# A change to a kernel

A Trainium2 kernel in raw Bass. Each change is traced through the code before it is run; then its result is given, and at the end why.

## The inputs

From the reference program:

~~~python
kernel_name = 'mk_macaron_d1_jaxref_r8_9a9d88'
~~~

The reference program's inputs, by name, type and shape:

~~~text
L0_attn_X: float32 [16, 256, 256]
L0_attn_Wq: float32 [256, 512]
L0_attn_Wk: float32 [256, 256]
L0_attn_Wv: float32 [256, 256]
L0_attn_Wo: float32 [512, 256]
L0_ffn_w_norm: float32 [256]
L0_ffn_w_router: float32 [256, 32]
L0_ffn_w_gate: float32 [32, 256, 176]
L0_ffn_w_up: float32 [32, 256, 176]
L0_ffn_w_down: float32 [32, 176, 256]
L0_ffn_sw_gate: float32 [256, 704]
L0_ffn_sw_up: float32 [256, 704]
L0_ffn_sw_down: float32 [704, 256]
L0_ffn_w_shared_gate: float32 [256, 1]
~~~

## The kernel

This version passes the check below. Parts that the changes do not touch are left out, as marked.

~~~python
from contextlib import ExitStack
import numpy as np
import concourse.bass as bass
from concourse import mybir
P = 128
F32 = mybir.dt.float32
F32R = mybir.dt.float32r
BF16 = mybir.dt.bfloat16
I32 = mybir.dt.int32
U32 = mybir.dt.uint32
ALU = mybir.AluOpType
ACT = mybir.ActivationFunctionType
AX = mybir.AxisListType
SEQS, SEQ, C = 16, 256, 256
T = SEQS * SEQ
KC = C // P
HEADS, KV_HEADS, HD = 16, 8, 32
REP = HEADS // KV_HEADS
E, TOPK, FE = 32, 4, 176
# ... lines 20 to 22 left out
BLK = 512
NB = T // BLK
TJ = BLK // P
MT = 6
LAST = FS - 5 * P
GU = 2 * MT - 1
# ... lines 29 to 33 left out
QK_SCALE = 256.0 ** -0.5
# ... lines 35 to 44 stand in the diff
def split_matmul(nc, out, w_hi, w_lo, x_hi, x_lo, first, last):
    nc.tensor.matmul(out, w_hi, x_hi, start=first, stop=False)
    nc.tensor.matmul(out, w_lo, x_hi, start=False, stop=False)
    return nc.tensor.matmul(out, w_hi, x_lo, start=False, stop=last)
def setup(nc, m, ins):
    ctx = ExitStack()
    with ctx:
# ... lines 52 to 97 left out
        with nc.Block() as block:
            @block.sync
            def _(sp):
# ... lines 101 to 118 left out
                for dst, src in loads:
                    sp.dma_start(dst, src, allow_slow_non_contiguous=True).then_inc(loaded, 16)
# ... lines 121 to 165 left out
def route_and_shared(nc, m, tag, src, acc, table):
    ctx = ExitStack()
    with ctx:
# ... lines 169 to 172 left out
        def sem(name):
            return ctx.enter_context(nc.semaphore(f"{name}_{tag}"))
# ... lines 175 to 220 left out
        marks = sem("marks")
# ... lines 222 to 227 left out
        z_stored = [sem("z_stored0"), sem("z_stored1")]
        zT_ready = sem("zT_ready")
# ... lines 230 to 240 left out
        scattered = [sem("scattered0"), sem("scattered1")]
        gu_ready = sem("gu_ready")
        silu_ready = sem("silu_ready")
        prod_ready = sem("prod_ready")
        a_hi_ready = sem("a_hi_ready")
        a_lo_ready = sem("a_lo_ready")
# ... lines 247 to 252 stand in the diff
        @block.sync
        def _(sp):
# ... lines 255 to 275 stand in the diff
            for q in range(2):
                sp.wait_ge(z_stored[q], 16 * (NB // 2))
# ... lines 278 to 284 stand in the diff
                wait_apart(pool, entry_ready, b + 1, pool_marks)
                for n in range(TJ * TOPK):
# ... lines 287 to 289 left out
                    ).then_inc(scattered[q], 16)
            last_slot = pool.to_reg(E * CAP - 1)
            roots(0, 0)
            roots(1, 1)
            scatter(0, 0)
# ... lines 295 to 301 stand in the diff
                pool.wait_ge(scattered[q], 16 * TJ * TOPK * (NB // 2))
        @block.tensor
        def _(pe):
            def transposes(b, q):
                pe.wait_ge(z_ready, TJ * (b + 1))
                at_least(pe, lo_ready, KC * b)
                for k in range(KC):
                    for j in range(TJ):
                        last = nc.tensor.transpose(zT[k][:, j * P:(j + 1) * P], z[:, q, j, k * P:(k + 1) * P], m.ident[:])
                    last.then_inc(zT_ready, 1)
            def router(b, q):
                pe.wait_ge(lo_ready, KC * (b + 1))
                at_least(pe, pos_used, b)
                for j in range(TJ):
                    for k in range(KC):
                        at = slice(j * P, (j + 1) * P)
                        last = split_matmul(nc, logits[:, j, :], x_hi[:, q, k, at], x_lo[:, q, k, at],
                                            m.router_hi[:, k, :], m.router_lo[:, k, :], k == 0, k == KC - 1)
                last.then_inc(logits_ready, 1)
            def positions(b):
                pe.wait_ge(mask_ready, b + 1)
                for j in range(TJ):
# ... lines 324 to 326 left out
                    last = nc.tensor.matmul(pos[:, j, :], m.ones_b[:], seen[:], start=False, stop=True)
# ... lines 328 to 347 stand in the diff
                                        m.down_hi[rows_, mt, :], m.down_lo[rows_, mt, :], mt == 0, mt == MT - 1)
                last.then_inc(down_ready, 1)
            def slot_of(b, q, ahead):
                for c in range(GU):
                    gate_up(b, q, c)
                    if ahead and c == 3:
                        transposes(b + 1, 1 - q)
                    if ahead and c == 6:
                        router(b + 1, 1 - q)
                for j in range(TJ):
# ... lines 358 to 363 stand in the diff
            with pe.Fori(0, NB // 2 - 1) as i:
                for q in range(2):
                    slot_of(i * 2 + q, q, True)
            slot_of(NB - 2, 0, True)
# ... lines 368 to 397 stand in the diff
                act.wait_ge(top_ready, b + 1)
                at_least(act, entry_ready, b)
# ... lines 400 to 408 stand in the diff
                    a_hi_part(b, mt - 1)
                    if ahead and mt == 1:
                        x_hi_parts(b + 1, 1 - q)
# ... lines 412 to 425 stand in the diff
            class Chain:
                start = 0
            def step(ins, apart=False):
                ins.then_inc(stat, 1)
                count[0] += 1
                if apart:
                    wait_apart(dve, stat, Chain.start + count[0], marks)
                else:
                    dve.wait_ge(stat, Chain.start + count[0])
            def statistics(b, q, n):
# ... lines 436 to 443 left out
                step(dve.tensor_scalar(var_in[:, q, 0, :], var, LN_EPS, None, ALU.add))
# ... lines 445 to 457 stand in the diff
                                             op0=ALU.mult, op1=ALU.add).then_inc(base_ready, 1)
# ... lines 459 to 479 left out
            def masks(b):
# ... lines 481 to 483 left out
                step(dve.tensor_tensor(
                    chosen[:], m.iota_e[:].unsqueeze(1).to_broadcast([P, TJ * TOPK, E]),
                    top_f[:].rearrange("p j k -> p (j k)").unsqueeze(2).to_broadcast([P, TJ * TOPK, E]), ALU.is_equal))
# ... lines 487 to 493 stand in the diff
                    dve.tensor_tensor(seen[:], seen[:], mask_sum[:], ALU.add)
                dve.tensor_scalar(past[:], pos, float(CAP), NO_SLOT, ALU.is_ge, ALU.mult)
                step(dve.scalar_tensor_tensor(out=place[:], in0=pos, scalar=float(E),
                                              in1=m.iota_e[:].unsqueeze(1).to_broadcast([P, TJ, E]), op0=ALU.mult,
                                              op1=ALU.add))
                step(dve.tensor_tensor(place_all[:], place[:], past[:], ALU.add))
# ... lines 500 to 506 stand in the diff
                dve.tensor_copy(entry[:, q, :, 0], m.tok_f[:, m.turn, :])
# ... lines 508 to 515 left out
                dve.tensor_scalar(m.tok_f[:, m.turn, :], m.tok_f[:, m.turn, :], float(BLK), None, ALU.add
# ... lines 517 to 525 stand in the diff
                else:
# ... lines 527 to 545 stand in the diff
                    a_lo_part(b, mt - 1)
                    if ahead and mt == 1:
# ... lines 548 to 552 left out
                a_lo_part(b, MT - 1)
# ... lines 554 to 580 stand in the diff
        def sb(name, shape, dt):
# ... lines 582 to 584 left out
        def sem(name):
            return ctx.enter_context(nc.semaphore(f"{name}_{tag}"))
        PAIRS = E // 2
        AHEAD = 2
# ... lines 589 to 604 left out
        cur_ready = sem("cur_ready")
        gathered = [sem("gathered0"), sem("gathered1")]
        xT_ready = sem("xT_ready")
        xT_copied = sem("xT_copied")
        gu_done = sem("gu_done")
        silu_done = sem("silu_done")
        prod_done = sem("prod_done")
        prodT_ready = sem("prodT_ready")
        prodT_copied = sem("prodT_copied")
        y_ready = sem("y_ready")
        y_scaled = sem("y_scaled")
        added = sem("added")
        marks = sem("marks")
        block = ctx.enter_context(nc.Block())
        @block.sync
        def _(sp):
# ... lines 621 to 630 left out
            sp.dma_start(slots[:], table.rearrange("(c e) w -> c e w", e=E)).then_inc(table_loaded, 16)
            for q in range(AHEAD):
# ... lines 633 to 649 stand in the diff
                        out=rows[:, q, s, :], out_offset=None, in_=m.z_rows,
                        in_offset=bass.IndirectOffsetOnAxis(ap=cur[:, q, s, 0:1], axis=0),
                        bounds_check=last_row, oob_is_err=False).then_inc(gathered[q], 16)
# ... lines 653 to 660 stand in the diff
                        bounds_check=last_row, oob_is_err=True).then_inc(added, 16)
# ... lines 662 to 665 left out
            with pool.Fori(0, PAIRS // AHEAD - 1) as i:
                for q in range(AHEAD):
                    add(i, q)
                    pool.wait_ge(added, i * (32 * AHEAD) + 32 * (q + 1))
                    fetch(i + 1, q, False)
            for q in range(AHEAD):
                add(PAIRS // AHEAD - 1, q)
# ... lines 673 to 741 stand in the diff
    with ctx:
# ... lines 743 to 746 left out
        def sem(name):
            return ctx.enter_context(nc.semaphore(f"{name}_at"))
        QT = SEQ // P
        GROUPS = 2
# ... lines 751 to 756 stand in the diff
        a = sb("a", [P, QT, C], F32)
# ... lines 758 to 774 left out
        y_hi = sb("y_hi", [P, GROUPS, W], F32R)
        y_lo = sb("y_lo", [P, GROUPS, W], F32R)
        scores = psum("scores", [P, JH, W])
        pv = psum("pv", [P, W])
        den = psum("den", [P, W])
        pj = [psum(f"pj{n}", [P, 2, SEQ]) for n in range(2)]
# ... lines 781 to 784 left out
        marks = sem("marks")
# ... lines 786 to 793 left out
        turned_ready = sem("turned_ready")
# ... lines 795 to 798 left out
        v_copied = sem("v_copied")
# ... lines 800 to 805 left out
        y_ready = sem("y_ready")
        y_hi_ready = sem("y_hi_ready")
        y_lo_ready = sem("y_lo_ready")
        out_ready = sem("out_ready")
        x2_ready = sem("x2_ready")
# ... lines 811 to 814 left out
        def _(sp):
            def load_norm(b, q):
                at_least(sp, a_ready, b - 1)
                sp.dma_start(xn[:, q], seq_rows(src, b)).then_inc(xn_loaded[q], 16)
            def load_residual(b, q, n):
                at_least(sp, stored[q], 16 * n)
                sp.dma_start(xr[:, q], seq_rows(src, b)).then_inc(xr_loaded[q], 16)
            def store(b, q):
                sp.wait_ge(x2_ready, b + 1)
# ... lines 824 to 836 stand in the diff
        @block.tensor
# ... lines 838 to 855 stand in the diff
                            chunk = 2 * ((n - 1) % PIECES) + c
                            last = split_matmul(nc, bank[:, c, :], m.qk_hi[:, k, chunk, :], m.qk_lo[:, k, chunk, :],
                                                aT_hi[:, k, :], aT_lo[:, k, :], k == 0, k == KC - 1)
                        else:
                            at = slice(c * P, (c + 1) * P)
                            last = split_matmul(nc, bank[:, c, :], aT_hi[:, k, at], aT_lo[:, k, at],
                                                m.v_hi[:, k, :], m.v_lo[:, k, :], k == 0, k == KC - 1)
                last.then_inc(piece_ready, 1)
            def score_unit(b, q, u):
                g, t = u // QT, u % QT
                at_least(pe, capped_ready, b * UNITS + u)
                if u == 0:
                    pe.wait_ge(qk_lo_ready, b * PIECES + PIECES)
                keys = slice(t * P, (t + 1) * P)
                n = REP * (SEQ - t * P)
                for k_part, q_part in ((qk_hi, qk_hi), (qk_lo, qk_hi), (qk_hi, qk_lo)):
                    for j in range(JH):
                        r = slice(j * HD, (j + 1) * HD)
                        last = nc.tensor.matmul(
# ... lines 875 to 877 left out
                last.then_inc(scores_ready, 1)
            def weighted_values(b, q, u):
                g, t = u // QT, u % QT
                pe.wait_ge(probs_ready, b * UNITS + u + 1)
# ... lines 882 to 932 stand in the diff
                act.wait_ge(aT_ready, b + 1)
                at_least(act, piece_ready, 4 * b)
                nc.scalar.copy(aT_hi[:], pj[0][:]).then_inc(aT_hi_ready, 1)
            def qk_hi_part(b, q, n):
                act.wait_ge(roped_ready, b * PIECES + n + 1)
                at_least(act, scores_ready, UNITS * (b - 1))
                c = 2 * ((n - 1) % PIECES)
                nc.scalar.copy(qk_hi[:, q, c:c + 2, :], roped[:, n]).then_inc(qk_hi_ready, 1)
# ... lines 941 to 947 stand in the diff
                at_least(act, exp_ready, b * UNITS + max(u - 1, 0))
                nc.scalar.activation(capped[:, u % 2, :, 0:n], scores[:, :, 0:n], ACT.Tanh,
                                     scale=QK_SCALE / SOFTCAP).then_inc(capped_ready, 1)
            def exponential(b, u):
                act.wait_ge(capped_ready, b * UNITS + u + 1)
                at_least(act, pv_done, b * UNITS + max(u - 1, 0))
                n = REP * (SEQ - u % QT * P)
                nc.scalar.activation(probs[:, u % 2, :, 0:n], capped[:, u % 2, :, 0:n], ACT.Exp,
                                     scale=SOFTCAP).then_inc(exp_ready, 1)
            def y_hi_part(b, g):
# ... lines 958 to 992 stand in the diff
                pool.wait_ge(var_ready, b + 1)
                pool.tensor_tensor(rstd[:], var_in[:], m.neg_half[:, 0, 0:QT], ALU.pow).then_inc(rstd_ready, 1)
            def rope(b, n):
                pool.wait_ge(turned_ready, b * PIECES + n + 1)
                at_least(pool, qk_lo_ready, b * PIECES + (n + 1 - PIECES))
                sin = m.sin[:].unsqueeze(1).to_broadcast([P, 2, SEQ])
                pool.tensor_tensor(by_sin[:, n], turned[:, n], sin, ALU.mult).then_inc(sin_done, 1)
                pool.wait_ge(sin_done, b * PIECES + n + 1)
                pool.tensor_tensor(roped[:, n], by_cos[:, n], by_sin[:, n], ALU.add).then_inc(roped_ready, 1)
            def causal(b, u):
                wait_apart(pool, exp_ready, b * UNITS + u + 1, pool_marks)
                n = REP * (SEQ - u % QT * P)
# ... lines 1005 to 1035 stand in the diff
                ins.then_inc(stat, 1)
                wait_apart(dve, stat, b * 2 + 1, marks)
                for t in range(QT):
                    ins = dve.bn_aggr(moments[:, t, :], stats[:, t, :])
# ... lines 1040 to 1045 stand in the diff
                    ins = dve.tensor_scalar(a[:, t, :], xn[:, q, t, :], moments[:, t, 0:1], rstd[:, t:t + 1],
                                            ALU.subtract, ALU.mult)
                ins.then_inc(a_ready, 1)
            def aT_lo_part(b):
                dve.wait_ge(aT_hi_ready, b + 1)
                dve.tensor_tensor(aT_lo[:], pj[0][:], aT_hi[:].bitcast(F32), ALU.subtract).then_inc(aT_lo_ready, 1)
            def turn(b, n):
# ... lines 1053 to 1059 stand in the diff
                dve.wait_ge(qk_hi_ready, b * PIECES + n + 1)
                c = 2 * ((n - 1) % PIECES)
                dve.tensor_tensor(qk_lo[:, q, c:c + 2, :], roped[:, n], qk_hi[:, q, c:c + 2, :].bitcast(F32),
                                  ALU.subtract).then_inc(qk_lo_ready, 1)
            def divide(b, g):
                dve.wait_ge(pv_done, b * UNITS + QT * (g + 1))
                dve.reciprocal(inv_den[:], den[:]).then_inc(inv_ready, 1)
                dve.wait_ge(inv_ready, b * GROUPS + g + 1)
                at_least(dve, y_hi_ready, b * GROUPS + g)
                dve.tensor_tensor(y[:], pv[:], inv_den[:], ALU.mult).then_inc(y_ready, 1)
            def y_lo_part(b, g):
                dve.wait_ge(y_hi_ready, b * GROUPS + g + 1)
                dve.tensor_tensor(y_lo[:, g, :], y[:], y_hi[:, g, :].bitcast(F32), ALU.subtract).then_inc(y_lo_ready, 1)
# ... lines 1073 to 1108 stand in the diff
    with ctx:
# ... lines 1110 to 1121 left out
        m.o_hi = sb("o_hi", [P, 4, C], F32R)
# ... lines 1123 to 1127 left out
        m.before = sb("before", [P, P], BF16)
# ... lines 1129 to 1140 left out
        m.turn = 0
# ... lines 1142 to 1151 left out
        m.turn = 1
# ... lines 1153 to 1177 left out
~~~

## The check

Each version is built for the chip and then run in the instruction-level simulator with its race detector on. The run must end, and the outputs must be finite and agree with the reference within bounds. A version can fail by a data race, a semaphore race, a deadlock, NaN or inf, wrong values, a read of memory that it has not written, or a refusal by the build. The simulator fills memory that was never written with NaN and refuses most reads of bytes that still belong to an earlier tile. The race detector takes semaphore waits and drains, with what follows from them, as order. Queue order serves between TensorE's matmuls and transposes, except in the row-tile case below; on another engine it does not order a compute instruction's write after an earlier compute instruction's read, whatever the distance. It also counts as data races, when nothing orders them, two engines on one PSUM bank and 32-partition quadrant, reads included; two matmuls from different row tiles of one tiling mode into one bank and quadrant; and two Pool instructions in which different Q7 cores both read or both write the same 16 partitions, the cores being counted from each operand's start partition. A wait on an engine's compute instruction covers its earlier compute instructions. Most reads of SBUF or PSUM bytes last written under another tensor's name are refused, padding included.

## Change 1, to the kernel above

~~~diff
--- before.py
+++ after.py
@@ -35,10 +35,14 @@
 FD = FE // 2
 class Memory:
     pass
-def at_least(engine, sem, value):
+CREDIT = 1
+def at_least(engine, sem, value, credit=0):
     if isinstance(value, int) and value <= 0:
         return
-    engine.wait_ge(sem, value)
+    engine.wait_ge(sem, value + credit)
+def give_credit(engine, *sems):
+    for sem in sems:
+        engine.sem_inc(sem, CREDIT)
 def wait_apart(engine, sem, value, marks):
     engine.wait_ge(sem, value)
     engine.sem_inc(marks, 1)
@@ -247,6 +251,7 @@
         down_ready = sem("down_ready")
         out_ready = sem("out_ready")
         out_stored = [sem("out_stored0"), sem("out_stored1")]
+        base_free = sem("base_free")
         def rows(b):
             return bass.ds(b * BLK, BLK)
         block = ctx.enter_context(nc.Block())
@@ -255,21 +260,29 @@
             def load(b, q):
                 at_least(sp, base_ready, TJ * (b - 1))
                 sp.dma_start(x[:, q], src[rows(b), :].rearrange("(j p) c -> p j c", p=P)).then_inc(x_loaded[q], 16)
+            def z_has_been_stored(q, n):
+                sp.wait_ge(z_stored[q], 16 * n)
+            def free_base(q, n):
+                sp.wait_ge(out_stored[q], 16 * n)
+                sp.sem_inc(base_free, 1)
             def store_z(b, q):
                 sp.wait_ge(z_ready, TJ * (b + 1))
                 sp.dma_start(m.z_rows[rows(b), :].rearrange("(j p) c -> p j c", p=P), z[:, q]).then_inc(z_stored[q], 16)
             def store_out(b, q):
-                sp.wait_ge(out_ready, TJ * (b + 1))
+                sp.wait_ge(out_ready, CREDIT + TJ * (b + 1))
                 sp.dma_start(acc[rows(b), :].rearrange("(j p) c -> p j c", p=P), base[:, q]).then_inc(out_stored[q], 16)
+            give_credit(sp, base_free)
             load(0, 0)
             load(1, 1)
             store_z(0, 0)
             with sp.Fori(0, NB // 2 - 1) as i:
                 for q in range(2):
                     b = i * 2 + q
+                    z_has_been_stored(q, i + 1)
                     load(b + 2, q)
                     store_z(b + 1, 1 - q)
                     store_out(b, q)
+                    free_base(q, i + 1)
             store_z(NB - 1, 1)
             store_out(NB - 2, 0)
             store_out(NB - 1, 1)
@@ -278,7 +291,8 @@
                 sp.wait_ge(out_stored[q], 16 * (NB // 2))
         @block.gpsimd
         def _(pool):
-            def roots(b, q):
+            def roots(b, q, n=0):
+                at_least(pool, scattered[q], 16 * TJ * TOPK * n)
                 pool.wait_ge(vars_ready, b + 1)
                 pool.tensor_tensor(rstd[:, q], var_in[:, q], m.neg_half[:], ALU.pow).then_inc(rstd_ready, 1)
             def scatter(b, q):
@@ -295,7 +309,7 @@
             with pool.Fori(0, NB // 2 - 1) as i:
                 for q in range(2):
                     b = i * 2 + q
-                    roots(b + 2, q)
+                    roots(b + 2, q, i + 1)
                     scatter(b + 1, 1 - q)
             scatter(NB - 1, 1)
             for q in range(2):
@@ -328,20 +342,20 @@
                 last.then_inc(pos_ready, 1)
             def gate_up(b, q, c):
                 if c < 3:
-                    at_least(pe, prod_ready, MT * b)
+                    at_least(pe, prod_ready, MT * b, CREDIT)
                 elif c % 2:
                     pe.wait_ge(silu_ready, b * MT + (c - 3) // 2 + 1)
                 else:
-                    pe.wait_ge(prod_ready, b * MT + (c - 3) // 2 + 1)
+                    pe.wait_ge(prod_ready, CREDIT + b * MT + (c - 3) // 2 + 1)
                 for k in range(KC):
                     last = split_matmul(nc, gu[c % 3][:], m.gu_hi[:, k, c, :], m.gu_lo[:, k, c, :],
                                         x_hi[:, q, k, :], x_lo[:, q, k, :], k == 0, k == KC - 1)
                 last.then_inc(gu_ready, 1)
             def down_proj(b, j):
-                at_least(pe, out_ready, TJ * b)
+                at_least(pe, out_ready, TJ * b, CREDIT)
                 for mt in range(MT):
                     if j == 0:
-                        pe.wait_ge(a_lo_ready, b * MT + mt + 1)
+                        pe.wait_ge(a_lo_ready, CREDIT + b * MT + mt + 1)
                     rows_ = slice(0, P if mt < MT - 1 else LAST)
                     at = slice(j * P, (j + 1) * P)
                     last = split_matmul(nc, down[j // 2][:, j % 2, :], a_hi[rows_, mt, at], a_lo[rows_, mt, at],
@@ -358,6 +372,7 @@
                     down_proj(b, j)
                     if ahead and j == 1:
                         positions(b + 1)
+            give_credit(pe, zT_ready, gu_ready, down_ready)
             transposes(0, 0)
             router(0, 0)
             positions(0)
@@ -368,30 +383,29 @@
             slot_of(NB - 1, 1, False)
         @block.scalar
         def _(act):
-            def scale_z(b, q, n):
+            def scale_z(b, q):
                 for j in range(TJ):
                     act.wait_ge(h_ready, b * TJ + j + 1)
                     if j == 0:
-                        at_least(act, zT_ready, KC * (b - 1))
-                        at_least(act, z_stored[q], 16 * n)
+                        at_least(act, zT_ready, KC * (b - 1), CREDIT)
                     nc.scalar.activation(z[:, q, j, :], h[:, j, :], ACT.Copy, scale=rstd[:, q, 1, j:j + 1]).then_inc(z_ready, 1)
             def x_hi_parts(b, q):
                 for k in range(KC):
-                    act.wait_ge(zT_ready, b * KC + k + 1)
+                    act.wait_ge(zT_ready, CREDIT + b * KC + k + 1)
                     if k == 0:
-                        at_least(act, gu_ready, GU * (b - 1))
+                        at_least(act, gu_ready, GU * (b - 1), CREDIT)
                     nc.scalar.activation(x_hi[:, q, k, :], zT[k][:], ACT.Copy, scale=m.w_norm[:, k:k + 1]).then_inc(hi_ready, 1)
             def silu_of(b, mt):
-                act.wait_ge(gu_ready, b * GU + 2 * mt + 1)
-                at_least(act, prod_ready, b * MT + max(mt - 1, 0))
+                act.wait_ge(gu_ready, CREDIT + b * GU + 2 * mt + 1)
+                at_least(act, prod_ready, b * MT + max(mt - 1, 0), CREDIT)
                 c = 2 * mt
                 if mt < MT - 1:
                     nc.scalar.activation(silu[:, mt % 2, :], gu[c % 3][:], ACT.Silu).then_inc(silu_ready, 1)
                 else:
                     nc.scalar.activation(silu[LAST:P, mt % 2, :], gu[c % 3][0:LAST, :], ACT.Silu).then_inc(silu_ready, 1)
             def a_hi_part(b, mt):
-                act.wait_ge(prod_ready, b * MT + mt + 1)
-                at_least(act, down_ready, TJ * b)
+                act.wait_ge(prod_ready, CREDIT + b * MT + mt + 1)
+                at_least(act, down_ready, TJ * b, CREDIT)
                 r = slice(0, P if mt < MT - 1 else LAST)
                 nc.scalar.copy(a_hi[r, mt, :], act_gu[r, mt % 2, :]).then_inc(a_hi_ready, 1)
             def exponentials(b):
@@ -400,9 +414,9 @@
                 nc.scalar.activation(exps[:], d[:], ACT.Exp).then_inc(exps_ready, 1)
                 nc.scalar.activation(exp_top[:], top[:], ACT.Exp).then_inc(exps_ready, 1)
                 nc.scalar.activation(exp_gate[:], gate_in[:], ACT.Exp, scale=-1.0).then_inc(exps_ready, 1)
-            def slot_of(b, q, ahead, n_next):
-                if ahead:
-                    scale_z(b + 1, 1 - q, n_next)
+            def slot_of(b, q, ahead):
+                if ahead:
+                    scale_z(b + 1, 1 - q)
                 silu_of(b, 0)
                 for mt in range(1, MT):
                     silu_of(b, mt)
@@ -412,14 +426,15 @@
                 a_hi_part(b, MT - 1)
                 if ahead:
                     exponentials(b + 1)
-            scale_z(0, 0, 0)
+            give_credit(act, a_hi_ready)
+            scale_z(0, 0)
             x_hi_parts(0, 0)
             exponentials(0)
             with act.Fori(0, NB // 2 - 1) as i:
-                slot_of(i * 2, 0, True, i)
-                slot_of(i * 2 + 1, 1, True, i + 1)
-            slot_of(NB - 2, 0, True, NB // 2 - 1)
-            slot_of(NB - 1, 1, False, 0)
+                for q in range(2):
+                    slot_of(i * 2 + q, q, True)
+            slot_of(NB - 2, 0, True)
+            slot_of(NB - 1, 1, False)
         @block.vector
         def _(dve):
             count = [0]
@@ -445,13 +460,13 @@
                 step(dve.reciprocal(var_in[:, q, 1, :], var_in[:, q, 0, :]))
                 step(dve.tensor_tensor(var_in[:, q, 1, :], var_in[:, q, 1, :], var, ALU.mult))
                 dve.tensor_scalar(var_in[:, q, 1, :], var_in[:, q, 1, :], RMS_EPS, None, ALU.add).then_inc(vars_ready, 1)
-            def normalise(b, q, n):
+            def normalise(b, q):
                 dve.wait_ge(rstd_ready, b + 1)
                 at_least(dve, z_ready, TJ * b)
                 for j in range(TJ):
                     dve.tensor_scalar(h[:, j, :], x[:, q, j, :], moments[:, q, j, 0:1], rstd[:, q, 0, j:j + 1],
                                       ALU.subtract, ALU.mult).then_inc(h_ready, 1)
-                at_least(dve, out_stored[q], 16 * n)
+                at_least(dve, base_free, b - 1, CREDIT)
                 dve.wait_ge(h_ready, TJ * (b + 1))
                 for j in range(TJ):
                     dve.scalar_tensor_tensor(out=base[:, q, j, :], in0=h[:, j, :], scalar=0.5, in1=x[:, q, j, :],
@@ -487,7 +502,7 @@
                 with nc.allow_low_precision(reason="zeros and ones"):
                     dve.tensor_reduce(mask[:], chosen[:].rearrange("p (j k) e -> p j e k", k=TOPK), AX.X,
                                       ALU.add).then_inc(mask_ready, 1)
-            def entries(b, q, n):
+            def entries(b, q):
                 dve.wait_ge(pos_ready, b + 1)
                 step(dve.tensor_reduce(mask_sum[:], mask[:].rearrange("p j e -> p e j"), AX.X, ALU.add))
                 with nc.allow_low_precision(reason="integers up to 32"):
@@ -500,7 +515,6 @@
                 step(dve.tensor_tensor(
                     picked[:].rearrange("p (j k) e -> p j k e", k=TOPK), chosen[:].rearrange("p (j k) e -> p j k e", k=TOPK),
                     place_all[:].unsqueeze(2).to_broadcast([P, TJ, TOPK, E]), ALU.mult))
-                at_least(dve, scattered[q], 16 * TJ * TOPK * n)
                 at_least(dve, entry_ready, b)
                 step(dve.tensor_reduce(slot_f[:], picked[:], AX.X, ALU.add))
                 dve.tensor_copy(slot[:, q, :], slot_f[:])
@@ -517,9 +531,9 @@
                                   ).then_inc(entry_ready, 1)
             def product(b, mt):
                 dve.wait_ge(silu_ready, b * MT + mt + 1)
-                dve.wait_ge(gu_ready, b * GU + min(2 * mt + 2, GU))
-                at_least(dve, a_hi_ready, b * MT + max(mt - 1, 0))
-                at_least(dve, a_lo_ready, b * MT + max(mt - 1, 0))
+                dve.wait_ge(gu_ready, CREDIT + b * GU + min(2 * mt + 2, GU))
+                at_least(dve, a_hi_ready, b * MT + max(mt - 1, 0), CREDIT)
+                at_least(dve, a_lo_ready, b * MT + max(mt - 1, 0), CREDIT)
                 if mt < MT - 1:
                     dve.tensor_tensor(act_gu[:, mt % 2, :], silu[:, mt % 2, :], gu[(2 * mt + 1) % 3][:],
                                       ALU.mult).then_inc(prod_ready, 1)
@@ -527,19 +541,19 @@
                     dve.tensor_tensor(act_gu[0:LAST, mt % 2, :], silu[LAST:P, mt % 2, :], gu[(2 * mt) % 3][LAST:P, :],
                                       ALU.mult).then_inc(prod_ready, 1)
             def a_lo_part(b, mt):
-                dve.wait_ge(a_hi_ready, b * MT + mt + 1)
+                dve.wait_ge(a_hi_ready, CREDIT + b * MT + mt + 1)
                 r = slice(0, P if mt < MT - 1 else LAST)
                 dve.tensor_tensor(a_lo[r, mt, :], act_gu[r, mt % 2, :], a_hi[r, mt, :].bitcast(F32),
                                   ALU.subtract).then_inc(a_lo_ready, 1)
             def outputs(b, q):
                 for j in range(TJ):
-                    dve.wait_ge(down_ready, b * TJ + j // 2 * 2 + 2)
+                    dve.wait_ge(down_ready, CREDIT + b * TJ + j // 2 * 2 + 2)
                     dve.scalar_tensor_tensor(out=base[:, q, j, :], in0=down[j // 2][:, j % 2, :],
                                              scalar=half_gate[:, q, j:j + 1], in1=base[:, q, j, :], op0=ALU.mult,
                                              op1=ALU.add).then_inc(out_ready, 1)
-            def slot_of(b, q, ahead, further, n_next, n_after):
-                if ahead:
-                    normalise(b + 1, 1 - q, n_next)
+            def slot_of(b, q, ahead, further, n_after):
+                if ahead:
+                    normalise(b + 1, 1 - q)
                 product(b, 0)
                 for mt in range(1, MT):
                     product(b, mt)
@@ -554,27 +568,28 @@
                 if further:
                     statistics(b + 2, q, n_after)
                 if ahead:
-                    entries(b + 1, 1 - q, n_next)
+                    entries(b + 1, 1 - q)
                 outputs(b, q)
+            give_credit(dve, prod_ready, out_ready, a_lo_ready)
             step(dve.memset(seen[:], 0.0))
             statistics(0, 0, 0)
-            normalise(0, 0, 0)
+            normalise(0, 0)
             statistics(1, 1, 0)
             x_lo_parts(0, 0)
             top_experts(0)
             masks(0)
-            entries(0, 0, 0)
+            entries(0, 0)
             head, count[0] = count[0], 0
             steps = 5 + 3 + 2 + 8
             with dve.Fori(0, NB // 2 - 1) as i:
                 for q in range(2):
                     Chain.start = i * (2 * steps) + (head + q * steps)
                     count[0] = 0
-                    slot_of(i * 2 + q, q, True, True, i if q == 0 else i + 1, i + 1)
+                    slot_of(i * 2 + q, q, True, True, i + 1)
                     assert count[0] == steps, count
             Chain.start, count[0] = head + (NB - 2) * steps, 0
-            slot_of(NB - 2, 0, True, False, NB // 2 - 1, 0)
-            slot_of(NB - 1, 1, False, False, 0, 0)
+            slot_of(NB - 2, 0, True, False, 0)
+            slot_of(NB - 1, 1, False, False, 0)
 def experts(nc, m, tag, acc, table, ins):
     ctx = ExitStack()
     with ctx:
@@ -633,17 +648,17 @@
                 load(0, q)
             with sp.Fori(1, PAIRS // AHEAD) as i:
                 for q in range(AHEAD):
-                    sp.wait_ge(y_ready, i * (2 * AHEAD) + (2 * q + 2 - 2 * AHEAD))
+                    sp.wait_ge(y_ready, CREDIT + i * (2 * AHEAD) + (2 * q + 2 - 2 * AHEAD))
                     load(i, q)
         @block.gpsimd
         def _(pool):
             def fetch(i, q, first):
                 pair = i * AHEAD + q
                 if not first:
-                    pool.wait_ge(y_scaled, pair * 2 - 2 * AHEAD + 2)
+                    pool.wait_ge(y_scaled, CREDIT + pair * 2 - 2 * AHEAD + 2)
                 pool.tensor_copy(cur[:, q], slots[:, bass.ds(pair * 2, 2), :]).then_inc(cur_ready, 1)
                 if not first:
-                    pool.wait_ge(xT_ready, pair * 2 - 2 * AHEAD + 2)
+                    pool.wait_ge(xT_ready, CREDIT + pair * 2 - 2 * AHEAD + 2)
                 wait_apart(pool, cur_ready, pair + 1, marks)
                 for s in range(2):
                     pool.indirect_dma_start(
@@ -653,8 +668,9 @@
             def add(i, q):
                 for s in range(2):
                     n = i * (2 * AHEAD) + (2 * q + s)
-                    at_least(pool, added, n * 16)
-                    wait_apart(pool, y_scaled, n + 1, marks)
+                    if s or isinstance(n, int):
+                        at_least(pool, added, n * 16)
+                    wait_apart(pool, y_scaled, CREDIT + n + 1, marks)
                     pool.indirect_dma_start(
                         out=acc, out_offset=bass.IndirectOffsetOnAxis(ap=cur[:, q, s, 0:1], axis=0),
                         in_=y[:, q, s, :], in_offset=None, compute_op=ALU.add,
@@ -673,69 +689,72 @@
             pool.wait_ge(added, 16 * E)
         @block.tensor
         def _(pe):
+            give_credit(pe, xT_ready, gu_done, prodT_ready, y_ready)
             with pe.Fori(0, PAIRS // AHEAD) as i:
                 for q in range(AHEAD):
                     n0 = i * (2 * AHEAD) + 2 * q
                     pe.wait_ge(gathered[q], i * 32 + 32)
-                    pe.wait_ge(xT_copied, n0)
+                    pe.wait_ge(xT_copied, CREDIT + n0)
                     for s in range(2):
                         for k in range(KC):
                             last = nc.tensor.transpose(xT_ps[s][:, k, :], rows[:, q, s, k * P:(k + 1) * P], m.ident[:])
                         last.then_inc(xT_ready, 1)
                     pe.wait_ge(w_loaded[q], i * 96 + 96)
-                    pe.wait_ge(prod_done, n0)
+                    pe.wait_ge(prod_done, CREDIT + n0)
                     for s in range(2):
-                        pe.wait_ge(xT_copied, n0 + (s + 1))
+                        pe.wait_ge(xT_copied, CREDIT + n0 + (s + 1))
                         for k in range(KC):
                             last = nc.tensor.matmul(gu_ps[s][:].rearrange("p a f -> p (a f)"), xT[:, s, k, :],
                                                     w_gu[:, q, s, k, :, :].rearrange("p a f -> p (a f)"),
                                                     start=k == 0, stop=k == KC - 1)
                         last.then_inc(gu_done, 1)
                     for s in range(2):
-                        pe.wait_ge(prod_done, n0 + (s + 1))
-                        pe.wait_ge(prodT_copied, n0)
+                        pe.wait_ge(prod_done, CREDIT + n0 + (s + 1))
+                        pe.wait_ge(prodT_copied, CREDIT + n0)
                         for k in range(2):
                             last = nc.tensor.transpose(prodT_ps[s][0:FD, k, :], prod[:, s, k * FD:(k + 1) * FD], m.ident[:])
                         last.then_inc(prodT_ready, 1)
                     for s in range(2):
-                        pe.wait_ge(prodT_copied, n0 + (s + 1))
-                        pe.wait_ge(y_scaled, n0)
+                        pe.wait_ge(prodT_copied, CREDIT + n0 + (s + 1))
+                        pe.wait_ge(y_scaled, CREDIT + n0)
                         for k in range(2):
                             last = nc.tensor.matmul(y_ps[s][:], prodT[:, s, k, :], w_down[:, q, s, k, :], start=k == 0,
                                                     stop=k == 1)
                         last.then_inc(y_ready, 1)
         @block.scalar
         def _(act):
+            give_credit(act, y_scaled)
             with act.Fori(0, PAIRS // AHEAD) as i:
                 for q in range(AHEAD):
                     n0 = i * (2 * AHEAD) + 2 * q
                     for s in range(2):
-                        act.wait_ge(gu_done, n0 + (s + 1))
-                        act.wait_ge(prod_done, n0)
+                        act.wait_ge(gu_done, CREDIT + n0 + (s + 1))
+                        act.wait_ge(prod_done, CREDIT + n0)
                         nc.scalar.activation(silu[:, s, :], gu_ps[s][:, 0, :], ACT.Silu).then_inc(silu_done, 1)
                     for s in range(2):
-                        act.wait_ge(y_ready, n0 + (s + 1))
-                        act.wait_ge(added, i * (32 * AHEAD))
+                        act.wait_ge(y_ready, CREDIT + n0 + (s + 1))
+                        act.wait_ge(cur_ready, i * AHEAD + (q + 1))
                         nc.scalar.activation(y[:, q, s, :], y_ps[s][:], ACT.Copy,
                                              scale=cur[:, q, s, 1:2].bitcast(F32)).then_inc(y_scaled, 1)
         @block.vector
         def _(dve):
+            give_credit(dve, xT_copied, prod_done, prodT_copied)
             with dve.Fori(0, PAIRS // AHEAD) as i:
                 for q in range(AHEAD):
                     n0 = i * (2 * AHEAD) + 2 * q
                     for s in range(2):
-                        dve.wait_ge(xT_ready, n0 + (s + 1))
-                        dve.wait_ge(gu_done, n0)
+                        dve.wait_ge(xT_ready, CREDIT + n0 + (s + 1))
+                        dve.wait_ge(gu_done, CREDIT + n0)
                         for k in range(KC):
                             ins_ = dve.tensor_scalar(xT[:, s, k, :], xT_ps[s][:, k, :], m.w_norm[:, k:k + 1], None, ALU.mult)
                         ins_.then_inc(xT_copied, 1)
                     for s in range(2):
                         dve.wait_ge(silu_done, n0 + (s + 1))
-                        dve.wait_ge(prodT_ready, n0)
+                        dve.wait_ge(prodT_ready, CREDIT + n0)
                         dve.tensor_tensor(prod[:, s, :], silu[:, s, :], gu_ps[s][:, 1, :], ALU.mult).then_inc(prod_done, 1)
                     for s in range(2):
-                        dve.wait_ge(prodT_ready, n0 + (s + 1))
-                        dve.wait_ge(y_ready, n0)
+                        dve.wait_ge(prodT_ready, CREDIT + n0 + (s + 1))
+                        dve.wait_ge(y_ready, CREDIT + n0)
                         dve.tensor_copy(prodT[:, s], prodT_ps[s][0:FD]).then_inc(prodT_copied, 1)
 def attention(nc, m, src, dst):
     ctx = ExitStack()
@@ -751,6 +770,7 @@
         UNITS = GROUPS * QT
         PIECES = 3
         JH = 4
+        PIECE_BANK = (1, 0, 1, 1)
         W = REP * SEQ
         xn = sb("xn", [P, 2, QT, C], F32)
         xr = sb("xr", [P, 2, QT, C], F32)
@@ -824,13 +844,14 @@
                 sp.dma_start(seq_rows(dst, b), xr[:, q]).then_inc(stored[q], 16)
             load_norm(0, 0)
             load_norm(1, 1)
+            for q in range(2):
+                load_residual(q, q, 0)
             with sp.Fori(0, SEQS // 2 - 1) as i:
                 for q in range(2):
-                    load_residual(i * 2 + q, q, i)
                     load_norm(i * 2 + (q + 2), q)
                     store(i * 2 + q, q)
+                    load_residual(i * 2 + (q + 2), q, i + 1)
             for q in range(2):
-                load_residual(SEQS - 2 + q, q, SEQS // 2 - 1)
                 store(SEQS - 2 + q, q)
             for q in range(2):
                 sp.wait_ge(stored[q], 16 * (SEQS // 2))
@@ -838,18 +859,18 @@
         def _(pe):
             def transposes(b):
                 pe.wait_ge(a_ready, b + 1)
-                at_least(pe, v_copied, b)
+                at_least(pe, x2_ready, b - 2)
                 for k in range(KC):
                     for t in range(QT):
                         last = nc.tensor.transpose(pj[0][:, k, t * P:(t + 1) * P], a[:, t, k * P:(k + 1) * P], m.ident[:])
                 last.then_inc(aT_ready, 1)
             def project(b, q, n):
-                bank = pj[1 - n % 2]
+                bank = pj[PIECE_BANK[n]]
                 if n == 0:
+                    at_least(pe, v_copied, b)
                     pe.wait_ge(aT_lo_ready, b + 1)
-                    at_least(pe, x2_ready, b - 1)
                 elif n >= 2:
-                    pe.wait_ge(turned_ready, b * PIECES + (n - 1))
+                    pe.wait_ge(turned_ready, b * PIECES + (1 if n == 2 else 3))
                 for c in range(2):
                     for k in range(KC):
                         if n < PIECES:
@@ -882,51 +903,60 @@
                 if t == 0:
                     at_least(pe, y_ready, b * GROUPS + g)
                 n = REP * (SEQ - t * P)
-                for bank, ones in ((pv, False), (den, True)):
+                for bank, ones in ((den, True), (pv, False)):
                     for j in range(JH):
                         w = m.ones_f[:] if ones else v[:, q, t, (JH * g + j) * HD:(JH * g + j + 1) * HD]
                         out = bank[j * HD:(j + 1) * HD, :].rearrange("p (r s) -> p r s", r=REP)[:, :, t * P:SEQ]
                         last = nc.tensor.matmul(out, w, probs[:, u % 2, j, 0:n].rearrange("p (r s) -> p r s", r=REP),
                                                 start=t == 0, stop=t == QT - 1)
                 last.then_inc(pv_done, 1)
-            def output(b, ahead):
+            def output(b):
                 pe.wait_ge(y_lo_ready, b * GROUPS + GROUPS)
-                pe.wait_ge(turned_ready, b * PIECES + (2 * PIECES if ahead else PIECES))
+                pe.wait_ge(turned_ready, (b + 2) * PIECES + 2 if not isinstance(b, int) else min(
+                    (b + 2) * PIECES + 2, SEQS * PIECES))
                 for t in range(QT):
                     for g in range(GROUPS):
                         for r in range(REP):
                             at = slice(r * SEQ + t * P, r * SEQ + (t + 1) * P)
                             n = REP * g + r
-                            last = split_matmul(nc, pj[1][:, t, :], y_hi[:, g, at], y_lo[:, g, at], m.o_hi[:, n, :],
+                            last = split_matmul(nc, pj[0][:, t, :], y_hi[:, g, at], y_lo[:, g, at], m.o_hi[:, n, :],
                                                 m.o_lo[:, n, :], n == 0, n == 3)
                 last.then_inc(out_ready, 1)
-            def slot_of(b, q, ahead):
+            def slot_of(b, q, behind=True, ahead=True, further=True):
                 score_unit(b, q, 0)
-                if ahead:
-                    transposes(b + 1)
+                if behind:
+                    weighted_values(b - 1, 1 - q, 3)
+                if ahead:
+                    project(b + 1, 1 - q, 0)
                 score_unit(b, q, 1)
+                if ahead:
+                    project(b + 1, 1 - q, 1)
                 weighted_values(b, q, 0)
-                if ahead:
-                    project(b + 1, 1 - q, 0)
                 score_unit(b, q, 2)
+                if ahead:
+                    project(b + 1, 1 - q, 2)
                 weighted_values(b, q, 1)
-                if ahead:
-                    project(b + 1, 1 - q, 1)
-                    project(b + 1, 1 - q, 2)
                 score_unit(b, q, 3)
+                if behind:
+                    output(b - 1)
                 weighted_values(b, q, 2)
                 if ahead:
                     project(b + 1, 1 - q, 3)
-                weighted_values(b, q, 3)
-                output(b, ahead)
+                if further:
+                    transposes(b + 2)
             transposes(0)
             for n in range(4):
                 project(0, 0, n)
-            with pe.Fori(0, SEQS // 2 - 1) as i:
+            transposes(1)
+            slot_of(0, 0, behind=False)
+            with pe.Fori(0, SEQS // 2 - 2) as i:
                 for q in range(2):
-                    slot_of(i * 2 + q, q, True)
-            slot_of(SEQS - 2, 0, True)
-            slot_of(SEQS - 1, 1, False)
+                    slot_of(i * 2 + (q + 1), 1 - q)
+            slot_of(SEQS - 3, 1)
+            slot_of(SEQS - 2, 0, further=False)
+            slot_of(SEQS - 1, 1, ahead=False, further=False)
+            weighted_values(SEQS - 1, 1, 3)
+            output(SEQS - 1)
         @block.scalar
         def _(act):
             def aT_hi_part(b):
@@ -941,7 +971,7 @@
             def copy_v(b, q):
                 act.wait_ge(piece_ready, 4 * b + 4)
                 at_least(act, pv_done, UNITS * (b - 1))
-                nc.scalar.copy(v[:, q], pj[0][:]).then_inc(v_copied, 1)
+                nc.scalar.copy(v[:, q], pj[PIECE_BANK[3]][:]).then_inc(v_copied, 1)
             def cap(b, u):
                 act.wait_ge(scores_ready, b * UNITS + u + 1)
                 n = REP * (SEQ - u % QT * P)
@@ -958,35 +988,40 @@
                 act.wait_ge(y_ready, b * GROUPS + g + 1)
                 at_least(act, out_ready, b)
                 nc.scalar.copy(y_hi[:, g, :], y[:]).then_inc(y_hi_ready, 1)
-            def slot_of(b, q, ahead):
+            def slot_of(b, q, behind=True, ahead=True, further=True):
                 cap(b, 0)
-                if ahead:
-                    aT_hi_part(b + 1)
                 exponential(b, 0)
                 cap(b, 1)
                 exponential(b, 1)
+                if behind:
+                    y_hi_part(b - 1, 1)
                 cap(b, 2)
                 if ahead:
                     qk_hi_part(b + 1, 1 - q, 0)
                 exponential(b, 2)
+                if ahead:
+                    qk_hi_part(b + 1, 1 - q, 1)
+                cap(b, 3)
+                exponential(b, 3)
                 y_hi_part(b, 0)
-                cap(b, 3)
-                if ahead:
-                    qk_hi_part(b + 1, 1 - q, 1)
-                exponential(b, 3)
                 if ahead:
                     qk_hi_part(b + 1, 1 - q, 2)
                     copy_v(b + 1, 1 - q)
-                y_hi_part(b, 1)
+                if further:
+                    aT_hi_part(b + 2)
             aT_hi_part(0)
             for n in range(PIECES):
                 qk_hi_part(0, 0, n)
             copy_v(0, 0)
-            with act.Fori(0, SEQS // 2 - 1) as i:
+            aT_hi_part(1)
+            slot_of(0, 0, behind=False)
+            with act.Fori(0, SEQS // 2 - 2) as i:
                 for q in range(2):
-                    slot_of(i * 2 + q, q, True)
-            slot_of(SEQS - 2, 0, True)
-            slot_of(SEQS - 1, 1, False)
+                    slot_of(i * 2 + (q + 1), 1 - q)
+            slot_of(SEQS - 3, 1)
+            slot_of(SEQS - 2, 0, further=False)
+            slot_of(SEQS - 1, 1, ahead=False, further=False)
+            y_hi_part(SEQS - 1, 1)
         @block.gpsimd
         def _(pool):
             def root(b):
@@ -1005,31 +1040,33 @@
                 diag = probs[:, u % 2, :, 0:n].rearrange("p j (r s) -> p j r s", r=REP)[:, :, :, 0:P]
                 pool.affine_select(out=diag, in_=diag, compare_op=ALU.is_ge, fill=zero, base=0,
                                    pattern=[[0, JH], [0, REP], [1, P]], channel_multiplier=-1).then_inc(probs_ready, 1)
-            def slot_of(b, ahead, further):
+            def slot_of(b, ahead=True, further=True):
                 causal(b, 0)
                 causal(b, 1)
                 if ahead:
                     rope(b + 1, 0)
+                    rope(b + 1, 1)
+                if further:
+                    root(b + 2)
                 causal(b, 2)
                 if ahead:
-                    rope(b + 1, 1)
                     rope(b + 1, 2)
                 causal(b, 3)
-                if further:
-                    root(b + 2)
             zero = pool.to_reg(0.0)
             root(0)
+            root(1)
             for n in range(PIECES):
                 rope(0, n)
-            root(1)
-            with pool.Fori(0, SEQS // 2 - 1) as i:
+            slot_of(0)
+            with pool.Fori(0, SEQS // 2 - 2) as i:
                 for q in range(2):
-                    slot_of(i * 2 + q, True, True)
-            slot_of(SEQS - 2, True, False)
-            slot_of(SEQS - 1, False, False)
+                    slot_of(i * 2 + (q + 1))
+            slot_of(SEQS - 3)
+            slot_of(SEQS - 2, further=False)
+            slot_of(SEQS - 1, ahead=False, further=False)
         @block.vector
         def _(dve):
-            def norm(b, q, n):
+            def statistics(b, q, n):
                 dve.wait_ge(xn_loaded[q], 16 * (n + 1))
                 for t in range(QT):
                     ins = dve.bn_stats(stats[:, t, :], xn[:, q, t, :])
@@ -1040,6 +1077,7 @@
                 ins.then_inc(stat, 1)
                 dve.wait_ge(stat, b * 2 + 2)
                 dve.tensor_scalar(var_in[:], moments[:, :, 1], LN_EPS, None, ALU.add).then_inc(var_ready, 1)
+            def normalise(b, q):
                 dve.wait_ge(rstd_ready, b + 1)
                 at_least(dve, aT_ready, b)
                 for t in range(QT):
@@ -1053,7 +1091,7 @@
                 dve.wait_ge(piece_ready, b * 4 + n + 1)
                 at_least(dve, roped_ready, b * PIECES + (n + 1 - PIECES))
                 cos = m.cos[:].unsqueeze(1).to_broadcast([P, 2, SEQ])
-                bank = pj[1 - n % 2]
+                bank = pj[PIECE_BANK[n]]
                 dve.tensor_tensor(by_cos[:, n], bank[:], cos, ALU.mult)
                 dve.stream_shuffle(turned[:, n], bank[:], [(i + HD // 2) % HD for i in range(HD)]).then_inc(turned_ready, 1)
             def qk_lo_part(b, q, n):
@@ -1073,36 +1111,52 @@
             def residual(b, q, n):
                 dve.wait_ge(out_ready, b + 1)
                 dve.wait_ge(xr_loaded[q], 16 * (n + 1))
-                dve.tensor_tensor(xr[:, q], xr[:, q], pj[1][:], ALU.add).then_inc(x2_ready, 1)
-            def slot_of(b, q, n, ahead, further):
-                if ahead:
-                    aT_lo_part(b + 1)
+                dve.tensor_tensor(xr[:, q], xr[:, q], pj[0][:], ALU.add).then_inc(x2_ready, 1)
+            def slot_of(b, q, n_behind, n_further, behind=True, ahead=True, further=True):
+                if behind:
+                    divide(b - 1, 1)
+                if ahead:
                     turn(b + 1, 0)
+                if behind:
+                    y_lo_part(b - 1, 1)
+                if ahead:
+                    turn(b + 1, 1)
+                if further:
+                    statistics(b + 2, q, n_further)
+                if ahead:
+                    qk_lo_part(b + 1, 1 - q, 0)
+                    turn(b + 1, 2)
                 divide(b, 0)
                 if ahead:
-                    qk_lo_part(b + 1, 1 - q, 0)
-                    turn(b + 1, 1)
-                    turn(b + 1, 2)
+                    qk_lo_part(b + 1, 1 - q, 1)
                 y_lo_part(b, 0)
-                if ahead:
-                    qk_lo_part(b + 1, 1 - q, 1)
+                if behind:
+                    residual(b - 1, 1 - q, n_behind)
+                if further:
+                    normalise(b + 2, q)
+                if ahead:
                     qk_lo_part(b + 1, 1 - q, 2)
-                divide(b, 1)
-                y_lo_part(b, 1)
                 if further:
-                    norm(b + 2, q, n + 1)
-                residual(b, q, n)
-            norm(0, 0, 0)
+                    aT_lo_part(b + 2)
+            statistics(0, 0, 0)
+            normalise(0, 0)
+            statistics(1, 1, 0)
             aT_lo_part(0)
+            normalise(1, 1)
             for n in range(PIECES):
                 turn(0, n)
                 qk_lo_part(0, 0, n)
-            norm(1, 1, 0)
-            with dve.Fori(0, SEQS // 2 - 1) as i:
-                for q in range(2):
-                    slot_of(i * 2 + q, q, i, True, True)
-            slot_of(SEQS - 2, 0, SEQS // 2 - 1, True, False)
-            slot_of(SEQS - 1, 1, SEQS // 2 - 1, False, False)
+            aT_lo_part(1)
+            slot_of(0, 0, 0, 1, behind=False)
+            with dve.Fori(0, SEQS // 2 - 2) as i:
+                slot_of(i * 2 + 1, 1, i, i + 1)
+                slot_of(i * 2 + 2, 0, i, i + 2)
+            slot_of(SEQS - 3, 1, SEQS // 2 - 2, SEQS // 2 - 1)
+            slot_of(SEQS - 2, 0, SEQS // 2 - 2, 0, further=False)
+            slot_of(SEQS - 1, 1, SEQS // 2 - 1, 0, ahead=False, further=False)
+            divide(SEQS - 1, 1)
+            y_lo_part(SEQS - 1, 1)
+            residual(SEQS - 1, 1, SEQS // 2 - 1)
 def build(nc, ins, out, stages=("r1", "e1", "att", "r2", "e2")):
     m = Memory()
     ctx = ExitStack()
~~~

### Trace

1. Hunks, in order.
   - Helpers: `at_least` gains `credit`; `give_credit` is added.
   - Routing: new semaphore `base_free`; SP gains `z_has_been_stored` and `free_base`; `roots` waits on `scattered[q]`. `scale_z`, `normalise` and `entries` lose their store and scatter waits. Credits go on `base_free`, zT, gu, down, prod, out, a_lo and a_hi.
   - Experts: credits on eight semaphores; ACT waits on `cur_ready` in place of `added`; the s=0 wait in `add` becomes conditional.
   - Attention: `PIECE_BANK = (1, 0, 1, 1)`; SP loads residuals earlier; the output moves to `pj[0]`; transposes run two blocks ahead; `norm` is split; tail work of block b-1 moves into slot b on every engine.

2. Do the routing credits match? Each credited semaphore is credited by the engine that later increments it, before its first increment. The printed waits on prod, gu, zT, down, out, a_hi and a_lo all add 1. `silu_ready` and `h_ready` are uncredited on both sides. Lines 459-479 and 548-552 are left out and not judged.

3. Is `base` free when `normalise` writes it? For b=2 the wait is `base_free` >= 1+1 = 2. SP reaches 2 after `store_out(0,0)` and `out_stored[0]` >= 16. With NB=8, block 7 waits for 7, which is the credit plus six frees, and the sixth is block 5. It closes exactly.

4. `scale_z` lost `z_stored`. SP now waits for `z_stored[q]` >= 16*(i+1) before `load(b+2, q)`. Then `x_loaded`, statistics, `h_ready` and ACT follow, so the rewrite of `z[:, q]` is ordered. `entries` lost `scattered`. `roots(b+2, q, i+1)` waits for it on Pool, and `rstd_ready` carries it to DVE's `normalise(b+2)` and then `entries(b+2)`. Trip i=0, q=1 needs `scatter(1,1)`, issued at q=0. Both are covered.

5. Experts: does ACT overwrite `y[:, q, s]` while an add reads it? ACT waits for `cur_ready` >= 2i+q+1. That copy sits in `fetch(i,q)`, behind `pool.wait_ge(added, ...)` for add(i-1,q): for i=1, q=0, `added` >= 32. The skipped s=0 wait needs 16*(4i+2q). The preceding printed wait gives 64i for q=0 and 64i+32 for q=1, the same numbers. The last pair has integer n and keeps the wait. Ordered.

6. Attention banks. `pj[0]` holds transposes(b+1), project(b+1,1), output(b-1), then transposes(b+2). The waits are `aT_lo_ready` >= b+2, `turned_ready` >= 3(b+1)+2, and `x2_ready` >= b. `pj[1]` holds pieces 0, 2 and 3, with waits `v_copied` >= b+1, turned 3(b+1)+1 and 3(b+1)+3. In slot 15 output(14) follows residual(13) with no transposes between them, but `y_lo_ready` >= 30 comes from a DVE instruction queued after residual(13). No bank race is found.

7. The DVE prologue runs `statistics(1,1,0)` straight after `normalise(0,0)`. Can bn_aggr(1) overwrite `moments` too early? The wait on bn_stats(1)'s `stat` covers earlier DVE instructions, `normalise(0)` included. `root(1)` overwrites `rstd` only after `var_ready` >= 2, incremented after those reads. Closed.

8. Indices of the new DVE slots. Slot 1 gets n_behind 0 and n_further 1; slot 2 gets 0 and 2; slot 13 gets 6 and 7. Each matches block//2. The counts themselves are right.

9. Can every wait on a load be met? SP in attention runs load_norm(0), load_norm(1) and residual loads 0 and 1. Then with i=0, q=0: `load_norm(2, 0)`, `store(0, 0)`, `load_residual(2, 0, 1)`. With q=1: `load_norm(3, 1)`, `store(1, 1)`. `store(0, 0)` begins with `sp.wait_ge(x2_ready, b + 1)`, that is `x2_ready` >= 1. SP is one instruction stream, so `load_norm(3, 1)` is issued only after that wait.

10. Who raises `x2_ready` to 1? Only `residual(0, 0, 0)`. DVE slot 0 is called with `behind=False`, so it has no residual. Slot 1 calls `residual(b - 1, 1 - q, n_behind)`, that is residual(0).

11. DVE slot 1 in order: divide(0,1), turn(2,0), y_lo_part(0,1), turn(2,1), `statistics(3, 1, 1)`, and only later qk_lo, turn(2,2), divide(1,0), y_lo_part(1,0), residual(0). `statistics(3, 1, 1)` starts with `dve.wait_ge(xn_loaded[q], 16 * (n + 1))`, that is `xn_loaded[1]` >= 32. `load_norm(1,1)` gives 16; the other 16 come from `load_norm(3,1)`.

12. Does slot 0 escape? `statistics(2, 0, 1)` needs `xn_loaded[0]` >= 32. `load_norm(2, 0)` is issued before any store and waits only for `a_ready` >= 1, so slot 0 goes through. In slot 1 the cycle is complete. DVE waits at statistics(3) for load_norm(3). SP waits at store(0) for `x2_ready` 1. That increment stands behind statistics(3) on DVE. No other queue issues a norm load, and DVE cannot pass its wait.

13. Was the former code exposed? There residual(0) ended slot 0, and norm(3) came in slot 1 after it, so store(0) was already releasable. The new order places residual one slot later and statistics before it; SP still stores before loading block 3.

14. Weighing. Routing and experts come first and nothing printed there fails. The SP and DVE cycle in attention depends on no timing and is met in slot 1 on every schedule. The forecast is a hang in the attention stage, DVE on `xn_loaded[1]` and SP on `x2_ready`, with the other engines starving behind them.

Verdict before the run: it deadlocks (chance of passing: 3 in 100).

### Result

The version deadlocked.

~~~text
DeadlockException: Deadlock detected!
simulate(): machine quiescent with 8 timeline(s) still parked — deadlock:
  Core 0: DVE waits for SP, SP waits for DVE.
  The program has branches, so an instruction said to be still to come may never run.
  Core 0: DVE is stuck at I-4720 (BNStats, kernel.py:1072): xn_loaded1_at (Sem160) is 16 and must be >= 32. SP I-2875 (DMACopy, kernel.py:838) would add 16, but comes 5 instructions after I-7675, where SP is stuck.
  Core 0: SP is stuck at I-7675 (FusedRegOps, just before kernel.py:844): x2_ready_at (Sem191) is 0 and must be >= 1. DVE I-4773 (TensorTensor, kernel.py:1114) would add 1, but comes 23 instructions after I-4720, where DVE is stuck; 5 more instructions would add to it.
  Core 0: PL is stuck at I-4441 (TensorTensor, kernel.py:1029): var_ready_at (Sem168) is 3 and must be >= 4. DVE I-4735 (TensorScalarPtr, kernel.py:1079) would add 1, but comes 7 instructions after I-4720, where DVE is stuck; 2 more instructions would add to it.
  Core 0: ACT is stuck at I-4132 (EventSemaphore, just before kernel.py:990): y_ready_at (Sem187) is 2 and must be >= 3. DVE I-4690 (TensorTensor, kernel.py:1107) adds 1 on each pass of its loop, and DVE is stuck in that loop at I-4720; 10 more instructions would add to it.
  Core 0: PE is stuck at I-3283 (RegisterAlu, just before kernel.py:910): probs_ready_at (Sem184) is 6 and must be >= 7. PL I-4410 (TensorScalarAffineSelect, kernel.py:
~~~

## Trying a fix

Steps 9 to 12 found it: DVE I-4720 is statistics(3) at `xn_loaded[1]` 16, needing 32; SP I-7675 is `store(0, 0)` at `x2_ready` 0. PL, ACT and PE starve behind DVE. The repair must issue `load_norm(b + 3)` before `store(b)` for every block.

~~~diff
--- before.py
+++ after.py
@@ -847,9 +847,14 @@
             for q in range(2):
                 load_residual(q, q, 0)
-            with sp.Fori(0, SEQS // 2 - 1) as i:
+            load_norm(2, 0)
+            with sp.Fori(0, SEQS // 2 - 2) as i:
                 for q in range(2):
-                    load_norm(i * 2 + (q + 2), q)
+                    load_norm(i * 2 + (q + 3), 1 - q)
                     store(i * 2 + q, q)
                     load_residual(i * 2 + (q + 2), q, i + 1)
+            load_norm(SEQS - 1, 1)
+            for q in range(2):
+                store(SEQS - 4 + q, q)
+                load_residual(SEQS - 2 + q, q, SEQS // 2 - 1)
             for q in range(2):
                 store(SEQS - 2 + q, q)
~~~

statistics(b+3) now waits for a load that needs only `a_ready` >= b+2, from normalise(b+1) in slot b-1. The same wait protects `xn`. The loop loads blocks 3 to 14, the peeled line block 15, and every block is stored once. Risk: a race or wrong value in later attention slots, which the hang kept from running; the bank and slot waits traced by hand hold, so passing is likely. Chance of passing: 86 in 100.

The patched version passed the check.

The run confirms that the changed SP order clears the hang; the version was not run on a chip. It cures the fault and gives up no part of the change. The cause's "must" and "for every block" are false: blocks 13 to 15 have no block b+3, and DVE could run the residual before the statistics. The forecast's "needs only" omits that SP first completes `store(b - 1)`; for b=0, `normalise(1, 1)` stands in the prologue.

## Why change 1 failed

The deciding rule comes from the code: each queue stops at its own unmet wait, and the increment it awaits sits behind the other queue's unmet wait. Before the change, residual(b) closed DVE slot b, ahead of every wait on a load queued behind that store. The Trainium skill's page on debugging hangs lists unsatisfiable semaphore waits as a hang cause, so a chip would hang too (not run).

The trace in hindsight. The forecast was right, and by the true cause. Steps 9 to 12 decided it. Step 12 also rightly let slot 0 through, since `load_norm(2, 0)` needs only `a_ready` >= 1. Step 1 is false in one detail that the verdict does not rest on: tail work of block b-1 moves into slot b on PE, ACT and DVE, not on every engine, since Pool's `slot_of` has no `behind` part and SP has no slots.

Step 2 left lines 459-479 and 548-552 unjudged. The patched version changes only SP's attention order, so it carries the same credits, the same `base_free`, the expert waits and `PIECE_BANK`. The doubts closed in steps 2 to 8 are thus settled for this check, though not for a chip.

To carry over. When a software pipeline moves a block's final step one slot later, recheck each DMA queue that issues later loads behind a store: the consumer must not wait for such a load before it makes the increment the store awaits.
